# A change to a kernel

A Trainium2 kernel in Tile. Each change is traced through the code before it is run; then its result is given, and at the end why.

## The inputs

From the reference program:

~~~python
kernel_name = 'mk_gnn_resnorm_d1_gnn_r8_42d599'
_drawn_inputs = setup_inputs
def setup_inputs(seed: int=0):
    np.random.seed(seed)
    _w = jnp.asarray
    def _rec_inputs():
        import jax
        import jax.numpy as jnp
        _gk = jax.random.key(seed)
        x = -0.000202 + 1 * jax.random.normal(jax.random.fold_in(_gk, 1), (6250, 128), jnp.float32)
        src = jax.random.randint(jax.random.fold_in(_gk, 2), (100000,), 0, 6250, jnp.int32)
        dst = jnp.minimum((6250 * jax.random.uniform(jax.random.fold_in(_gk, 3), (100000,)) ** 2.0).astype(jnp.int32), 49999)
        _o = jnp.argsort(dst, stable=True)
        src = src[_o]
        dst = dst[_o]
        return (x, src, dst)
    x, src, dst = _rec_inputs()
    def _L0_gnn_setup():
        import jax, jax.numpy as jnp
        import numpy as np
        N_NODES = 6250
        N_EDGES = 100000
        NODE_DIM = 128
        HIDDEN = 256
        def _glorot(key, shape):
            fan_in, fan_out = (shape[0], shape[1])
            lim = np.sqrt(6.0 / (fan_in + fan_out)).astype(np.float32)
            return jax.random.uniform(key, shape, jnp.float32, -lim, lim)
        key = jax.random.key(seed)
        ks = jax.random.split(key, 12)
        node_features = jax.random.normal(ks[0], (N_NODES, NODE_DIM), jnp.float32)
        edge_index = jax.random.randint(ks[1], (2, N_EDGES), 0, N_NODES, jnp.int64)
        return {'node_features': node_features, 'edge_index': edge_index, 'Wm1': _glorot(ks[2], (2 * NODE_DIM, HIDDEN)), 'bm1': jnp.zeros((HIDDEN,), jnp.float32), 'Wm2': _glorot(ks[3], (HIDDEN, HIDDEN)), 'bm2': jnp.zeros((HIDDEN,), jnp.float32), 'Wm3': _glorot(ks[4], (HIDDEN, NODE_DIM)), 'bm3': jnp.zeros((NODE_DIM,), jnp.float32), 'Wn1': _glorot(ks[5], (2 * NODE_DIM, HIDDEN)), 'bn1': jnp.zeros((HIDDEN,), jnp.float32), 'Wn2': _glorot(ks[6], (HIDDEN, NODE_DIM)), 'bn2': jnp.zeros((NODE_DIM,), jnp.float32)}
    _L0_gnn_all = _L0_gnn_setup()
    _L0_gnn_in = {k: v for k, v in _L0_gnn_all.items() if k in ('Wm1', 'bm1', 'Wm2', 'bm2', 'Wm3', 'bm3', 'Wn1', 'bn1', 'Wn2', 'bn2')}
    del _L0_gnn_all
    return {'x': x, 'src': src, 'dst': dst, 'L0_gnn_Wm1': _L0_gnn_in['Wm1'], 'L0_gnn_bm1': _L0_gnn_in['bm1'], 'L0_gnn_Wm2': _L0_gnn_in['Wm2'], 'L0_gnn_bm2': _L0_gnn_in['bm2'], 'L0_gnn_Wm3': _L0_gnn_in['Wm3'], 'L0_gnn_bm3': _L0_gnn_in['bm3'], 'L0_gnn_Wn1': _L0_gnn_in['Wn1'], 'L0_gnn_bn1': _L0_gnn_in['bn1'], 'L0_gnn_Wn2': _L0_gnn_in['Wn2'], 'L0_gnn_bn2': _L0_gnn_in['bn2']}
def setup_inputs(seed=0):
    import zlib
    import numpy as np
    out = dict(_drawn_inputs(seed))
    spreads = {'L0_gnn_bm1': (0.0, 0.79),
     'L0_gnn_bm2': (0.0, 0.382),
     'L0_gnn_bm3': (0.0, 0.382),
     'L0_gnn_bn1': (0.0, 0.1),
     'L0_gnn_bn2': (0.0, 0.1)}
    factors = {}
    for name, (base, spread) in spreads.items():
        noise = np.random.default_rng([zlib.crc32(name.encode()), seed]).standard_normal(out[name].shape)
        drawn = base * np.exp(spread * noise) if base else spread * noise
        out[name] = jnp.asarray(drawn.astype(out[name].dtype))
    for name, factor in factors.items():
        out[name] = (out[name] * factor).astype(out[name].dtype)
    return out
~~~

## The kernel

This version passes the check below. Parts that the changes do not touch are left out, as marked.

~~~python
import math
from contextlib import ExitStack
import concourse.bass as bass
import concourse.tile as tile
from concourse import mybir
from concourse.bass import ds
from concourse.masks import make_identity
from concourse._compat import with_exitstack
F32 = mybir.dt.float32
BF16 = mybir.dt.bfloat16
I32 = mybir.dt.int32
AF = mybir.ActivationFunctionType
ALU = mybir.AluOpType
AX = mybir.AxisListType
ENG = mybir.EngineType
PSUM = bass.MemoryType.PSUM
DRAM = bass.MemoryType.DRAM
P = 128
EPS = 1e-5
NONE = 16384
WN = 32
WB = 21
QUADS = 42
HALVES = 54
PAIRS = 80
XS = 1
B_EARLY = 4
AHEAD = 3
B_FROM = 11
@with_exitstack
def kernel_body(
    ctx: ExitStack,
    tc: tile.TileContext,
    x: bass.AP,
    src: bass.AP,
    dst: bass.AP,
    wm1: bass.AP,
    bm1: bass.AP,
# ... lines 39 to 44 left out
    wn2: bass.AP,
    bn2: bass.AP,
    out: bass.AP,
):
    nc = tc.nc
    N, D = x.shape
    E = src.shape[0]
    H = wm1.shape[1]
    HC = H // P
    GT = 4
    GE = GT * P
    HE = 2 * P
    NG = -(-E // GE)
    NGF = E // GE
    LAST = E - NGF * GE
    LT = -(-LAST // P)
    NT = -(-N // P)
    NTF = N // P
    NPAD = NT * P
    NQ = 2 * WN
    R = NG // 2
# ... lines 66 to 70 left out
    NACC = N + WN
    wide_of = [GT] * (2 * QUADS) + [2] * (2 * (PAIRS - QUADS)) + [1] * (NG - 2 * PAIRS)
    unit_at, units = [], 0
# ... lines 74 to 76 left out
    const = ctx.enter_context(tc.tile_pool(name="const", bufs=1))
    dram = ctx.enter_context(tc.tile_pool(name="dram", bufs=1, space=DRAM))
    srcT = const.tile([P, NG, GT], I32, name="srcT")
    srcX = const.tile([P, 2 * XS, GT], I32, name="srcX")
    srcP = const.tile([P, 4, GT], I32, name="srcP")
    dloc = const.tile([P, NG, GT], F32, name="dloc")
    starts_i = const.tile([WN + 1, NG * GT], I32, name="starts_i")
    tilei, uniti = starts_i[0:1], starts_i[WN:WN + 1]
    morei = const.tile([1, NG], I32, name="morei")
    again_i = const.tile([1, 1], I32, name="again_i")
    x_sb = const.tile([P, NT, D], F32, name="x_sb")
    xT = const.tile([P, NT * P], F32, name="xT")
    acc = const.tile([P, HC + 1, NACC], F32, name="acc")
    atab = dram.tile([NT * P, H], F32, name="atab")
    btab = dram.tile([NPAD, 3, H], BF16, name="btab")
    reltab = dram.tile([2, NG, HE], BF16, name="reltab")
    dpad = dram.tile([NG * GE], I32, name="dpad")
    basetab = dram.tile([NG * GT], F32, name="basetab")
    ident = const.tile([P, P], F32, name="ident")
    make_identity(nc, ident)
    iota_n = const.tile([P, 1, WN], F32, name="iota_n")
    nc.gpsimd.iota(iota_n, pattern=[[0, 1], [1, WN]], base=0, channel_multiplier=0,
                   allow_small_or_imprecise_dtypes=True)
    iota_b = const.tile([P, 1, WN], F32, name="iota_b")
    nc.vector.tensor_copy(iota_b, iota_n)
    nc.vector.memset(iota_b[:, :, WB:], 4.0 * NONE)
    row_i = const.tile([P, 1], I32, name="row_i")
    nc.gpsimd.iota(row_i, pattern=[[0, 1]], base=0, channel_multiplier=1)
    in_pairs = const.tile([R, 1], F32, name="in_pairs")
    in_quads = const.tile([R, 1], F32, name="in_quads")
    in_halves = const.tile([R, 1], F32, name="in_halves")
    for t, n in ((in_pairs, PAIRS), (in_quads, QUADS), (in_halves, HALVES)):
        nc.vector.tensor_scalar(t, row_i[:R], float(n), None, op0=ALU.is_lt)
    NB = 2 * P
    pieces = [(n0, min(n0 + NB, N)) for n0 in range(0, N, NB)]
    def due_row(n1):
        u = math.sqrt(n1 / N)
        return math.ceil((u + 5.5 * math.sqrt(u * (1 - u) / E)) * E / (2 * GE))
    due = [min(due_row(n1), R) for _, n1 in pieces]
    ended = const.tile([R, 1], F32, name="ended")
    nc.vector.memset(ended, 0.0)
    made = const.tile([R, 1], F32, name="made")
    nc.vector.tensor_scalar(made, row_i[:R], float(P), float(-WB - 1), op0=ALU.mult, op1=ALU.add)
    nc.vector.tensor_scalar(made, made, float(B_EARLY * P - WB - 1), float(N - 1), op0=ALU.max, op1=ALU.min)
    p_i = const.tile([P, 1], I32, name="p_i")
    for h in range(2):
        nc.gpsimd.iota(p_i[h * NQ:(h + 1) * NQ, :], pattern=[[0, 1]], base=0, channel_multiplier=1)
    nc.vector.tensor_scalar(p_i, p_i, 43.0, None, op0=ALU.mult)
    nc.vector.tensor_scalar(p_i, p_i, 7, None, op0=ALU.logical_shift_right)
    iota_p = const.tile([P, 1], F32, name="iota_p")
    past = const.tile([P, 1], F32, name="past")
    nc.vector.tensor_copy(iota_p, p_i)
    nc.vector.tensor_scalar(past, iota_p, float(WB), 4.0 * NONE, op0=ALU.is_ge, op1=ALU.mult)
    nc.vector.tensor_add(iota_p, iota_p, past)
    row_of = const.tile([P, 1], F32, name="row_of")
    nc.vector.tensor_copy(row_of, row_i)
    for r in due:
        if r < R:
            nc.vector.scalar_tensor_tensor(ended, row_of[:R], float(r), ended, op0=ALU.is_ge, op1=ALU.add)
    nc.vector.tensor_scalar(ended, ended, float(NB), None, op0=ALU.mult)
    ones3 = const.tile([WN, P], BF16, name="ones3")
    nc.vector.tensor_scalar(ones3, row_of[:WN].to_broadcast([WN, P]), 3.0, None, op0=ALU.is_lt)
    term_of = const.tile([WN, 3], F32, name="term_of")
    for k in range(3):
        nc.vector.tensor_scalar(term_of[:, k:k + 1], row_of[:WN], float(k), None, op0=ALU.is_equal)
    eps = const.tile([P, 1], F32, name="eps")
    nc.vector.memset(eps, EPS)
    zero = const.tile([P, 1], F32, name="zero")
    nc.vector.memset(zero, 0.0)
    def load_rows(eng, t, edges):
        row = 2 * GE
        full = E // row // 16 * 16
        eng.dma_start(t[:full, :], edges[: full * row].rearrange("(r e) -> r e", e=row))
        for r in range(full, R):
            n = min(row, E - r * row)
            eng.dma_start(t[r:r + 1, :n], edges[r * row:r * row + n].rearrange("(r e) -> r e", r=1))
    w1 = const.tile([P, 2, H], F32, name="w1")
    w2 = const.tile([P, HC, H], F32, name="w2")
    w3 = const.tile([P, HC, D], F32, name="w3")
    b1 = const.tile([P, HC], F32, name="b1")
    b2 = const.tile([P, HC], F32, name="b2")
    nb2 = const.tile([P, 1, H], F32, name="nb2")
    b3 = const.tile([P, 1], F32, name="b3")
    b23 = const.tile([P, 1], F32, name="b23")
    bu1 = const.tile([P, HC], F32, name="bu1")
    wu1 = const.tile([P, 2, H], F32, name="wu1")
    wu2 = const.tile([P, HC, D], F32, name="wu2")
    bu2t = const.tile([WN, 1, D], BF16, name="bu2t")
    x_flat = x_sb.rearrange("p t d -> p (t d)")
    NH = GT * (H + 1)
    h2s = [x_flat[:, k * NH:(k + 1) * NH].rearrange("p (j h) -> p j h", j=GT) for k in range(4)]
    SPARE = 4 * NH
    WAIT = 3
    assert SPARE + 2 * 3 * H + 2 * H <= NT * P
    b_rows = x_flat[:, SPARE:SPARE + 2 * 3 * H].bitcast(BF16).rearrange("p (t c h) -> p t c h", t=4, c=3)
    b_rest = x_flat[:, SPARE + 2 * 3 * H:SPARE + 2 * 3 * H + 2 * H].rearrange("p (t h) -> p t h", t=2)
    assert 2 * 4 * NB <= NT * P - SPARE
    def node_part(k, at, n):
        at = SPARE + k % 2 * 4 * NB + at * NB
        return x_flat[:, at:at + n * NB]
    acc_flat = acc.rearrange("p c n -> p (c n)")
    def scratch(at, n, p=P):
        return acc_flat[:p, at:at + n]
    x_rows = [scratch(g * GE, GE).rearrange("p (j d) -> p j d", j=GT) for g in range(2 * XS)]
    x_turned = [scratch((2 * XS + k) * GE, GE) for k in range(2)]
    assert (XS + 1) * 2 * GE <= NACC
    def b_terms(t0, pbt, bt, rest):
        m = min(2, NT - t0)
        i = t0 % 4
        terms = bt[:, i:i + m]
        nc.scalar.copy(terms[:, :, 0], pbt[:, :m])
        nc.vector.tensor_sub(rest[:, :m], pbt[:, :m], terms[:, :, 0])
        nc.scalar.copy(terms[:, :, 1], rest[:, :m])
        nc.vector.tensor_sub(terms[:, :, 2], rest[:, :m], terms[:, :, 1])
        if i + m == 4 or t0 + m == NT:
            n0 = (t0 - i) * P
            nc.sync.dma_start(btab[n0:n0 + (i + m) * P].rearrange("(p i) c h -> p i c h", p=P), bt[:, :i + m])
    edge = ExitStack()
    ld = edge.enter_context(tc.tile_pool(name="ld", bufs=4, side="right"))
    with tc.tile_pool(name="prep", bufs=1) as prep, tc.tile_pool(name="pp", bufs=3, space=PSUM) as pp, tc.tile_pool(
        name="pb", bufs=5, space=PSUM
    ) as pb:
        AT = 2 * NACC
# ... lines 200 to 204 left out
        HEAD = 2 * XS * GT
        src_h = prep.tile([HEAD, P], I32, name="src_h")
        src_hf = prep.tile([HEAD, P], F32, name="src_hf")
# ... lines 208 to 233 left out
        RT = 2 * GT
        lm = prep.tile([R, RT], F32, name="lm")
        least = lm
        most = prep.tile([R, RT], F32, name="most")
        span_i = prep.tile([R, RT], I32, name="span_i")
        more = prep.tile([R, 2, RT], F32, name="more")
        offs = prep.tile([R, 2, RT], F32, name="offs")
        first_of = prep.tile([R, RT], F32, name="first_of")
        worst = prep.tile([R, 2, 2], F32, name="worst")
        ints = prep.tile([R, RT + 2], I32, name="ints")
        def by_tile(ap):
            return ap.rearrange("r (k e) -> r k e", e=P)
# ... lines 246 to 304 left out
            def row_of_table(ap, n, k):
                return ap[:, :n * k].rearrange("o (r k) -> o r k", k=k)
# ... lines 307 to 320 left out
        BLOCKS = -(-NT // 4)
        def heads():
            ph = pp.tile([P, HEAD], F32, name="ph", tag="pp")
            nc.tensor.transpose(ph, src_hf, ident[:HEAD, :HEAD])
            nc.vector.tensor_copy(srcX.rearrange("p g j -> p (g j)"), ph)
            for g in range(2 * XS):
                for j in range(GT):
                    nc.gpsimd.indirect_dma_start(
                        out=x_rows[g][:, j, :], out_offset=None, in_=x[:, :],
                        in_offset=bass.IndirectOffsetOnAxis(ap=srcX[:, g, j:j + 1], axis=0))
        def products(t0, m, k):
            pbt = pb.tile([P, 2, H], F32, name="pbt")
            for a in range(m):
                nc.tensor.matmul(pbt[:, a, :], xT[:, (t0 + a) * P:(t0 + a + 1) * P], w1[:, k, :],
                                 start=True, stop=True)
            return pbt
        def a_table(t0, copy, rows):
            m = min(2, NT - t0)
            copy(rows[:, t0 % 4:t0 % 4 + m], products(t0, m, 0)[:, :m])
        def a_store(t0, rows):
            m = min(4, NT - t0)
            nc.sync.dma_start(atab[t0 * P:(t0 + m) * P, :].rearrange("(p i) h -> p i h", p=P), rows[:, :m])
        def turn(t0):
            m = min(4, NT - t0)
            pt = pp.tile([P, 4, P], F32, name="pt", tag="pp")
            for i in range(m):
                n = min(P, N - (t0 + i) * P)
                nc.tensor.transpose(pt[:, i, :n], x_sb[:n, t0 + i, :], ident[:n, :n])
            w = min(m * P, N - t0 * P)
            nc.scalar.copy(xT[:, t0 * P:t0 * P + w], pt.rearrange("p i n -> p (i n)")[:, :w])
        def columns(s):
            ps = pp.tile([P, GT, R], F32, name="ps", tag="pp")
            pd = pp.tile([P, GT, R], F32, name="pd", tag="pp")
            for j in range(GT):
                nc.tensor.transpose(ps[:, j, :], src_f[:, s * GE + j * P:s * GE + (j + 1) * P], ident[:R, :R])
            for j in range(GT):
                nc.tensor.transpose(pd[:, j, :], dst_f[:, s, j * P:(j + 1) * P], ident[:R, :R])
            nc.vector.tensor_copy(srcT.rearrange("p (r s) j -> p s j r", s=2)[:, s], ps)
            nc.scalar.copy(dloc.rearrange("p (r s) j -> p s j r", s=2)[:, s], pd)
# ... lines 360 to 362 left out
        for i in range(BLOCKS):
            tiles = range(4 * i, min(4 * i + 4, NT), 2)
            rows = ld.tile([P, GT, H], F32, name="rows")
# ... lines 366 to 376 left out
        for _ in work:
            pass
        nc.vector.tensor_scalar(nb2, nb2, -1.0, None, op0=ALU.mult)
        for t0 in range(0, B_EARLY, 2):
            b_terms(t0, products(t0, 2, 1), b_rows, b_rest)
    def late_loads():
        nc.sync.dma_start(w3, wm3.rearrange("(k p) h -> p k h", p=P))
        nc.sync.dma_start(wu1, wn1.rearrange("(k p) h -> p k h", p=P))
        with nc.allow_non_contiguous_dma(reason="a bias, one value a partition"):
            nc.sync.dma_start(b2, bm2.rearrange("(c p) -> p c", p=P))
            nc.sync.dma_start(b3, bm3.rearrange("(c p) -> p c", p=P))
            nc.sync.dma_start(bu1, bn1.rearrange("(c p) -> p c", p=P))
        nc.sync.dma_start(wu2, wn2.rearrange("(k p) h -> p k h", p=P))
    with edge, tc.tile_pool(name="wk", bufs=2) as wk, tc.tile_pool(
        name="p1", bufs=2, space=PSUM
    ) as p1, tc.tile_pool(name="p2", bufs=4, space=PSUM) as p2:
        h2s.append(wk.tile([P, GT, H + 1], F32, name="h2_more", bufs=1))
        for t in h2s:
            nc.vector.memset(t[:, :, H:], 1.0)
        def bank():
            return p2.tile([P, 2, H], F32, name="bank")
        def flat_bank():
            return bank().rearrange("p t h -> p (t h)")
        def gather(idx):
            ag = ld.tile([P, GT, H], F32, name="rows")
            for j in range(GT):
                nc.gpsimd.indirect_dma_start(
                    out=ag[:, j, :], out_offset=None, in_=atab[:, :],
                    in_offset=bass.IndirectOffsetOnAxis(ap=idx[:, j:j + 1], axis=0))
            return ag
        halves = [slice(h * NQ, (h + 1) * NQ) for h in range(2)]
        def fetch(firsts, nk):
            bw = ld.tile([P, 2, H], BF16, name="terms", bufs=6)
            for j in range(0, len(firsts), 2 // nk):
                terms = btab[ds(firsts[j], WB + 1)].rearrange("n c h -> (n c) h")
                nc.sync.dma_start(bw[halves[j // 2], j % 2, :], terms[:NQ])
            return bw
        def places(q):
            rb = ld.tile([P, 4, HE], BF16, name="places", bufs=2)
            for h, half in enumerate(halves):
                rows = reltab[h, 4 * q:4 * q + 4].rearrange("(o g) e -> o g e", o=1)
                nc.sync.dma_start(rb[half], rows.to_broadcast([NQ, 4, HE]))
            return rb
        def hot_rows(rb):
            oht = wk.tile([P, 2, HE], BF16, name="oht")
            nc.vector.tensor_scalar(oht, rb, iota_p, None, op0=ALU.is_equal)
            return oht
        def hot_nodes(dl, ng, iota):
            oh = wk.tile([P, 2, GT, WN], F32, name="oh", bufs=6)
            nc.vector.tensor_tensor(oh[:, :ng].rearrange("p g j n -> p (g j) n"),
                                    iota.to_broadcast([P, ng * GT, WN]),
                                    dl.rearrange("p (j o) -> p j o", o=1).to_broadcast([P, ng * GT, WN]),
                                    op=ALU.is_equal)
            return oh
        def x_turn(g):
            px, xt = flat_bank(), x_turned[g % 2]
            for j in range(GT):
                nc.tensor.transpose(px[:, j * P:(j + 1) * P], x_rows[g][:, j, :], ident)
            (nc.scalar.copy if g % 2 else nc.vector.tensor_copy)(xt, px)
            return xt
        def first_layer(ag, bw, oht, nt, nk, xt=None):
            nh = nt // 2
            ph = p1.tile([P, 2, HC, HE], F32, name="ph")
            for c in range(HC):
                if xt is not None:
                    for h in range(nh):
                        nc.tensor.matmul(ph[:, h, c, :], w1[:, 0, c * P:(c + 1) * P], xt[:, h * HE:(h + 1) * HE],
                                         start=(c == 0), stop=False, skip_group_check=True)
                    continue
                for u in range(GT):
                    for h in range(nh):
                        nc.tensor.matmul(ph[:, h, c, u * NQ:(u + 1) * NQ], ag[halves[h], u, c * P:(c + 1) * P],
                                         ident[halves[h], halves[h]], is_transpose=True,
                                         start=(c == 0 and u == 0), stop=False, skip_group_check=True)
            n = HE // nk
            for c in range(HC):
                for k in range(nk):
                    for h in range(nh):
                        nc.tensor.matmul(ph[:, h, c, k * n:(k + 1) * n], bw[halves[h], k, c * P:(c + 1) * P],
                                         oht[halves[h], k * n:(k + 1) * n], start=False, stop=True,
                                         skip_group_check=True)
            h1 = wk.tile([P, HC, GE], F32, name="h1", bufs=3)
            for c in range(HC):
                nc.scalar.activation(h1[:, c, :nh * HE].rearrange("p (h e) -> p h e", h=nh), ph[:, :nh, c, :],
                                     AF.Relu, bias=b1[:, c:c + 1])
            return h1
        def second_layer(h1, h2, nt):
            for j0 in range(0, nt, 2):
                ph2 = bank()
                for j in range(j0, j0 + 2):
                    for c in range(HC):
                        nc.tensor.matmul(ph2[:, j - j0, :], h1[:, c, j * P:(j + 1) * P],
                                         w2[:, c, :], start=(c == 0), stop=(c == HC - 1))
                nc.vector.tensor_tensor(h2[:, j0:j0 + 2, :H], ph2, nb2.to_broadcast([P, 2, H]), op=ALU.max)
        def sums(banks):
            pgs = []
            for windows in banks:
                pg = flat_bank()
                for t in range(max(map(len, windows))):
                    for w, tiles in enumerate(windows):
                        oh, h2 = tiles[t]
                        nc.tensor.matmul(pg[w * WN:(w + 1) * WN, :H + 1], oh, h2, start=(t == 0),
                                         stop=(t == len(tiles) - 1), skip_group_check=True)
                pgs.append(pg)
            return pgs
        def part_of(pgs, nts):
            part = wk.tile([P, 2, H + 1], F32, name="part", bufs=1)
            for i, (pg, nt) in enumerate(zip(pgs, nts)):
                nc.scalar.copy(part[:nt * WN, i], pg[:nt * WN, :H + 1])
            return part
        def turned(part, nts):
            pts = [flat_bank()[:, :2 * (HC + 1) * NQ].rearrange("p (g c q) -> p g c q", g=2, q=NQ) for _ in range(2)]
            for i, nt in enumerate(nts):
                for c in range(HC + 1):
                    for h in range(nt // 2):
                        rows = (part[halves[h], i, c * P:(c + 1) * P] if c < HC
                                else part[halves[h], i, H:].to_broadcast([NQ, P]))
                        nc.tensor.matmul(pts[h][:, i, c, :], rows, ident[halves[h], halves[h]], is_transpose=True,
                                         start=True, stop=True, skip_group_check=True)
            return pts
        def add_up(pts, firsts, nts):
            for h in range(2):
                for i in range(len(nts)):
                    for j in range(2 * h, min(2 * h + 2, nts[i])):
                        window = acc[:, :, ds(firsts[i][j], WN)]
                        k = j % 2 * WN
                        nc.vector.tensor_add(window, window, pts[h][:, i, :, k:k + WN])
        def load_bases(ap, n, engine):
            _, firsts = nc.values_load_multi_w_load_instructions(
                ap[:, :n], engines=(engine,), min_val=0, max_val=N - 1,
                skip_runtime_bounds_check_because="the least of a window's destinations, or that "
                "and further windows, held to the nodes")
            return list(firsts)
        NP = NG // 2
        NTS = [GT if g < NGF else LT for g in range(NG)]
        st = {}
        def nk_of(g):
            return 1 if g < 2 * HALVES else 2
        def make_hot(p):
            ohts[p] = hot_rows(rels[p // 2][:, 2 * (p % 2):2 * (p % 2) + 2])
            ohs[p] = hot_nodes(dloc[:, 2 * p:2 * p + 2, :].rearrange("p g j -> p (g j)"), 2, iota_n)
        def units_of(g):
            q, n = g // 2, wide_of[g]
            tiles = [(ohs[q][:, g % 2, j, :], h2s[g % len(h2s)][:, j, :]) for j in range(NTS[g])]
            return [tiles[j:j + n] for j in range(0, NTS[g], n)]
        PIECE = -(-NACC // 8)
        clears = [acc[:, c, k * PIECE:min((k + 1) * PIECE, NACC)] for c in reversed(range(HC + 1)) for k in range(8)]
        def clear(n):
            for k in range(n):
                if k % 2:
                    nc.scalar.copy(clears[0], zero.to_broadcast(list(clears[0].shape)))
                else:
                    nc.vector.memset(clears[0], 0.0)
                clears.pop(0)
        def shape_of(k):
            w = pieces[k][1] - pieces[k][0]
            n = max(1, w // P)
            return w, n, w // n
        def strided(ap, k):
            w, n, r = shape_of(k)
            return ap.rearrange("p (n i) -> p i n", i=n)
        def x_of(k):
            n0, n1 = pieces[k]
            if n1 - n0 < NB:
                return xT[:, n0:n1]
            at = n0 // (2 * NB) * 2 * NB
            half = slice((n0 - at) // 4, (n0 - at) // 4 + P // 2)
            return xT[:, at:at + 2 * NB].rearrange("p (j i n) -> p i n j", j=2, i=2)[:, :, half]
        def rows_of(tab, k):
            n0, n1 = pieces[k]
            return tab[n0:n1, :].rearrange("(p i) d -> p i d", i=shape_of(k)[1])
        def node_sums(k):
            n0, n1 = pieces[k]
            w, n, r = shape_of(k)
            xr = wk.tile([P, 2, D], F32, name="xr")
            nc.sync.dma_start(xr[:r, :n], rows_of(x, k))
            pmt = flat_bank()
            for c in range(HC):
                nc.tensor.matmul(pmt[:, :w], w3[:, c, :], acc[:, c, n0:n1], start=(c == 0), stop=(c == HC - 1))
            agg, rc = node_part(k, 0, 1)[:, :w], node_part(k, 1, 1)[:, :w]
            nc.vector.tensor_scalar_max(rc, acc[:, HC, n0:n1], 1.0)
            nc.vector.reciprocal(rc, rc)
            by_i = agg.rearrange("p (i n) -> p i n", i=n)
            nc.vector.scalar_tensor_tensor(by_i, strided(acc[:, HC, n0:n1], k), b23, strided(pmt[:, :w], k),
                                           op0=ALU.mult, op1=ALU.add)
            nc.vector.tensor_mul(by_i, by_i, strided(rc, k))
            return agg, xr
        def node_hidden(k, agg, xr):
            w, n, r = shape_of(k)
            put = bank()
            for c in range(HC):
                here = put[:, c, :w]
                if n == 2:
                    here = here.rearrange("p (i n j) -> p i n j", i=2, j=2)
                nc.tensor.matmul(here, wu1[:, 0, c * P:(c + 1) * P], x_of(k), start=(c == 0), stop=False,
                                 skip_group_check=True)
            u = node_part(k, 2, 2).rearrange("p (c n) -> p c n", c=HC)
            for c in range(HC):
                nc.tensor.matmul(put[:, c, :w], wu1[:, 1, c * P:(c + 1) * P], agg, start=False, stop=True,
                                 skip_group_check=True)
            for c in range(HC):
                nc.scalar.activation(u[:, c, :w], put[:, c, :w], AF.Relu, bias=bu1[:, c:c + 1])
            return u, xr
        def node_rows(k, u, xr):
            w, n, r = shape_of(k)
            pot = flat_bank().rearrange("p (i d) -> p i d", d=D)
            nc.tensor.matmul(pot[:r, :n], ones3[:, :r], bu2t.to_broadcast([WN, n, D]), start=True, stop=False,
                             skip_group_check=True)
            for i in range(n):
                for c in range(HC):
                    nc.tensor.matmul(pot[:r, i, :], u[:, c, i * P:i * P + r], wu2[:, c, :],
                                     start=False, stop=(c == HC - 1), skip_group_check=True)
            y = wk.tile([P, 2, D], F32, name="y")
            nc.vector.scalar_tensor_tensor(y[:r, :n], xr[:r, :n], 2.0, pot[:r, :n], op0=ALU.mult, op1=ALU.add)
            stats = wk.tile([P, 2, 6], F32, name="stats")
            mv = wk.tile([P, 2, 2], F32, name="mv")
            for i in range(n):
                nc.vector.bn_stats(stats[:r, i, :], y[:r, i, :])
                nc.vector.bn_aggr(mv[:r, i, :], stats[:r, i, :])
            sd = wk.tile([P, 2], F32, name="sd")
            nc.scalar.activation(sd[:r, :n], mv[:r, :n, 1], AF.Sqrt, bias=eps[:r])
            rs = wk.tile([P, 2], F32, name="rs")
            nc.vector.reciprocal(rs[:r, :n], sd[:r, :n])
            sh = wk.tile([P, 2], F32, name="sh")
            nc.vector.scalar_tensor_tensor(sh[:r, :n], mv[:r, :n, 0], -1.0, rs[:r, :n], op0=ALU.mult, op1=ALU.mult)
            for i in range(n):
                nc.scalar.activation(y[:r, i, :], y[:r, i, :], AF.Identity, bias=sh[:r, i:i + 1], scale=rs[:r, i:i + 1])
            return y
        def node_store(k, y):
            w, n, r = shape_of(k)
            nc.sync.dma_start(rows_of(out, k), y[:r, :n, :])
        def sources(g):
            return srcP[:, g % 4, :] if g > AHEAD else srcT[:, g, :]
        ohs, ohts, rels, jobs = {}, {}, {}, {}
        for g in range(0, 2 * QUADS, 4):
            jobs[g + 3 + WAIT] = range(g, g + 4)
        for g in range(2 * QUADS, 2 * PAIRS, 2):
            jobs[g + 1 + WAIT] = range(g, g + 2)
        for g in range(2 * PAIRS, NG):
            jobs[g + WAIT] = [g]
        B_STEPS = B_FROM + 2 * (NT - B_EARLY) + 2
        added = {g: at + 1 for at, gs in jobs.items() for g in gs}
        begins, step = {}, B_STEPS
        for k, r in enumerate(due):
            step = max(step, max(added[g] for g in range(min(2 * r, NG))))
            begins[step] = k
            step += 2
        assert max(begins) < NG + 5
        hidden, ended_rows, stores = None, None, None
        turning = None
        rels[0] = places(0)
        xts = {0: x_turn(0)}
        make_hot(0)
        for i in range(NG + 10):
            if i == 20:
                late_loads()
                none = wk.tile([16, (NG * GE - E) // 16 + 1], I32, name="none", bufs=1)
                nc.vector.memset(none, NONE)
                nc.sync.dma_start(dpad[E - 16:].rearrange("(p e) -> p e", p=16), none)
                nc.sync.dma_start(dpad[:E].rearrange("(p e) -> p e", p=16), dst.rearrange("(p e) -> p e", p=16))
                bu2 = wk.tile([WN, D], F32, name="bu2", bufs=1)
                bu2_terms = wk.tile([WN, 3, D], BF16, name="bu2_terms", bufs=1)
                nc.sync.dma_start(bu2, bn2.rearrange("(o h) -> o h", o=1).to_broadcast([WN, D]))
            if i < NG:
                bw = fetch(load_bases(tilei[0:1, i * GT:(i + 1) * GT], NTS[i], ENG.SP), nk_of(i))
                if i % 4 == 0 and i + 4 < NG:
                    rels[i // 4 + 1] = places(i // 4 + 1)
                st[i] = dict(bw=bw, ag=gather(sources(i)) if i >= 2 * XS else None)
            g = i - 2
            if g < 0:
                continue
            if turning:
                part, gs, nw = turning
                firsts = load_bases(uniti[0:1, unit_at[gs[0]]:unit_at[gs[0]] + nw], nw, ENG.DVE)
                add_up(turned(part, [nw]), [firsts], [nw])
                turning = None
            if g < NG:
                s = st[g]
                s["h1"] = first_layer(s.pop("ag"), s.pop("bw"), ohts[g // 2][:, g % 2], NTS[g], nk_of(g),
                                      xts.pop(g, None))
                if g + 1 < 2 * XS:
                    xts[g + 1] = x_turn(g + 1)
                if g % 2 == 0 and g + 2 < NG:
                    make_hot(g // 2 + 1)
            if AHEAD < g + AHEAD < NG:
                nc.scalar.copy(srcP[:, (g + AHEAD) % 4, :], srcT[:, g + AHEAD, :])
            if g in jobs:
                gs = jobs.pop(g)
                units_now = [w for k in gs for w in units_of(k)]
                turning = part_of(sums([units_now]), [len(units_now)]), gs, len(units_now)
            if 0 <= g - 1 < NG:
                second_layer(st.pop(g - 1)["h1"], h2s[(g - 1) % len(h2s)], NTS[g - 1])
            if stores:
                node_store(*stores)
            stores = ended_rows and (ended_rows[0], node_rows(*ended_rows))
            ended_rows = hidden and (hidden[0], *node_hidden(*hidden))
            hidden = None
            if g in begins:
                hidden = begins[g], *node_sums(begins[g])
            if g < 6:
                clear(4)
            t0 = B_EARLY + (g - B_FROM) // 2
            if g >= B_FROM and (g - B_FROM) % 4 == 0 and t0 < NT:
                pbt = bank()
                for a in range(min(2, NT - t0)):
                    nc.tensor.matmul(pbt[:, a, :], xT[:, (t0 + a) * P:(t0 + a + 1) * P], w1[:, 1, :],
                                     start=True, stop=True)
                b_terms(t0, pbt, b_rows, b_rest)
            if g == 60:
                most_more = wk.tile([1, 1], F32, name="most_more", bufs=1)
                nc.vector.tensor_reduce(most_more, morei, AX.X, ALU.max)
                nc.vector.tensor_scalar(again_i, most_more, 1.0, None, op0=ALU.min)
                pb3 = bank().rearrange("p t h -> p (t h)")[:, :1]
                for c in range(HC):
                    nc.tensor.matmul(pb3, w3[:, c, :], b2[:, c:c + 1], start=(c == 0), stop=(c == HC - 1))
                nc.vector.tensor_add(b23, b3, pb3)
                for c in range(3):
                    nc.vector.tensor_copy(bu2_terms[:, c], bu2)
                    nc.vector.tensor_sub(bu2, bu2, bu2_terms[:, c])
                nc.vector.tensor_scalar(bu2t[:, 0], bu2_terms[:, 0], term_of[:, :1], None, op0=ALU.mult)
                for c in (1, 2):
                    nc.vector.scalar_tensor_tensor(bu2t[:, 0], bu2_terms[:, c], term_of[:, c:c + 1], bu2t[:, 0],
                                                   op0=ALU.mult, op1=ALU.add)
        assert not st and not jobs and not turning and not clears and not xts
        assert not hidden and not ended_rows and not stores
        turns.close()
        order.close()
        dpad_row = dpad.rearrange("(o e) -> o e", o=1)
        again = nc.values_load(
            again_i[0:1, 0:1], min_val=0, max_val=1,
            skip_runtime_bounds_check_because="0 or 1, by its computation")
        with tc.For_i(0, again, 1):
            with tc.For_i(0, NG, 1) as g:
                more = nc.values_load(
                    morei[0:1, ds(g, 1)], min_val=0, max_val=N // 16,
                    skip_runtime_bounds_check_because="the difference of two nodes over 16")
                dcol = wk.tile([P, GT], I32, name="dcol", bufs=1)
                bcol = wk.tile([P, GT], F32, name="bcol", bufs=1)
                dl = wk.tile([P, GT], F32, name="dl", bufs=1)
                db = wk.tile([P, HE], I32, name="db", bufs=1)
                with nc.allow_non_contiguous_dma(reason="a destination a partition"):
                    nc.sync.dma_start(dcol, dpad[ds(g * GE, GE)].rearrange("(j p) -> p j", p=P))
                for h, half in enumerate(halves):
                    nc.sync.dma_start(db[half], dpad_row[:, ds(g * GE + h * HE, HE)].to_broadcast([NQ, HE]))
                nc.sync.dma_start(bcol, basetab.rearrange("(o t) -> o t", o=1)[:, ds(g * GT, GT)].to_broadcast([P, GT]))
                nc.vector.tensor_sub(dl, dcol, bcol)
                with tc.For_i(0, more, 1):
                    idx = wk.tile([P, GT], I32, name="idx")
                    nc.vector.tensor_copy(idx, srcT[:, ds(g, 1), :].rearrange("p o j -> p (o j)"))
                    pbc = wk.tile([P, 2], F32, name="pbc")
                    for h, half in enumerate(halves):
                        nc.vector.tensor_scalar(pbc[half], bcol[half, 2 * h:2 * h + 2], iota_p[half], None, op0=ALU.add)
                    ti = wk.tile([1, GT], I32, name="ti")
                    nc.vector.tensor_scalar_min(ti, tilei[0:1, ds(g * GT, GT)], float(N - 1))
                    ag, bw = gather(idx), fetch(load_bases(ti, GT, ENG.SP), 2)
                    oht = wk.tile([P, 2, HE], BF16, name="oht")
                    for k in range(2):
                        nc.vector.tensor_scalar(oht[:, 0, k * P:(k + 1) * P], db[:, k * P:(k + 1) * P], pbc[:, k:k + 1],
                                                None, op0=ALU.is_equal)
                    oh = hot_nodes(dl, 1, iota_b)
                    h1 = first_layer(ag, bw, oht[:, 0], GT, 2)
                    second_layer(h1, h2s[0], GT)
                    part = part_of(sums([[[(oh[:, 0, j, :], h2s[0][:, j, :])] for j in range(GT)]]), [GT])
                    add_up(turned(part, [GT]), [load_bases(ti, GT, ENG.DVE)], [GT])
                    for t, by in ((tilei[0:1, ds(g * GT, GT)], float(WB)), (bcol, float(WB)), (dl, -float(WB))):
                        nc.vector.tensor_scalar(t, t, by, None, op0=ALU.add)
            for k in range(len(pieces)):
                node_store(k, node_rows(k, *node_hidden(k, *node_sums(k))))
_INS = ['x', 'src', 'dst', 'L0_gnn_Wm1', 'L0_gnn_bm1', 'L0_gnn_Wm2', 'L0_gnn_bm2', 'L0_gnn_Wm3',
        'L0_gnn_bm3', 'L0_gnn_Wn1', 'L0_gnn_bn1', 'L0_gnn_Wn2', 'L0_gnn_bn2']
_OUTS = [((6250, 128), 'float32')]
def kernel(**inputs):
# ... lines 749 to 752 left out
    from concourse.bass_utils import run_bass_kernel_spmd as _run
    nc = _bacc.Bacc("TRN2", target_bir_lowering=False, num_devices=1)
    arrays, args = {}, []
    for name in _INS:
        a = _np.ascontiguousarray(inputs[name])
        arrays[f"in_{name}_dram"] = a
        args.append(nc.dram_tensor(f"in_{name}_dram", a.shape, _mybir.dt.from_np(a.dtype), kind="ExternalInput").ap())
    for i, (shape, dtype) in enumerate(_OUTS):
        dt = _mybir.dt.from_np(_np.dtype(dtype))
        args.append(nc.dram_tensor(f"out_{i}_dram", shape, dt, kind="ExternalOutput").ap())
# ... lines 763 to 768 left out
~~~

## The check

Each version is built for the chip and then run in the instruction-level simulator with its race detector on. The run must end, and the outputs must be finite and agree with the reference within bounds. A version can fail by a data race, a semaphore race, a deadlock, NaN or inf, wrong values, a read of memory that it has not written, or a refusal by the build. The simulator fills memory that was never written with NaN and refuses most reads of bytes that still belong to an earlier tile. Tile gives a tile its slot at its first write; tiles of one tag take their slots in the order in which the code first writes them, while other ready work may be reordered; a deadlock over slots is found when the kernel is built.

## Change 1, to the kernel above

~~~diff
--- before.py
+++ after.py
@@ -25,8 +25,7 @@
 PAIRS = 80
 XS = 1
 B_EARLY = 4
-AHEAD = 3
-B_FROM = 11
+B_FROM = 10
 @with_exitstack
 def kernel_body(
     ctx: ExitStack,
@@ -116,7 +115,7 @@
     ended = const.tile([R, 1], F32, name="ended")
     nc.vector.memset(ended, 0.0)
     made = const.tile([R, 1], F32, name="made")
-    nc.vector.tensor_scalar(made, row_i[:R], float(P), float(-WB - 1), op0=ALU.mult, op1=ALU.add)
+    nc.vector.tensor_scalar(made, row_i[:R], float(P), float(-5 * P - WB - 1), op0=ALU.mult, op1=ALU.add)
     nc.vector.tensor_scalar(made, made, float(B_EARLY * P - WB - 1), float(N - 1), op0=ALU.max, op1=ALU.min)
     p_i = const.tile([P, 1], I32, name="p_i")
     for h in range(2):
@@ -166,7 +165,6 @@
     NH = GT * (H + 1)
     h2s = [x_flat[:, k * NH:(k + 1) * NH].rearrange("p (j h) -> p j h", j=GT) for k in range(4)]
     SPARE = 4 * NH
-    WAIT = 3
     assert SPARE + 2 * 3 * H + 2 * H <= NT * P
     b_rows = x_flat[:, SPARE:SPARE + 2 * 3 * H].bitcast(BF16).rearrange("p (t c h) -> p t c h", t=4, c=3)
     b_rest = x_flat[:, SPARE + 2 * 3 * H:SPARE + 2 * 3 * H + 2 * H].rearrange("p (t h) -> p t h", t=2)
@@ -545,24 +543,24 @@
         def rows_of(tab, k):
             n0, n1 = pieces[k]
             return tab[n0:n1, :].rearrange("(p i) d -> p i d", i=shape_of(k)[1])
-        def node_sums(k):
+        def node_stage(k, apart):
             n0, n1 = pieces[k]
             w, n, r = shape_of(k)
             xr = wk.tile([P, 2, D], F32, name="xr")
             nc.sync.dma_start(xr[:r, :n], rows_of(x, k))
+            agg, rc = node_part(k, 0, 1)[:, :w], node_part(k, 1, 1)[:, :w]
+            nc.vector.tensor_scalar_max(rc, acc[:, HC, n0:n1], 1.0)
+            nc.vector.reciprocal(rc, rc)
+            if apart:
+                yield
             pmt = flat_bank()
             for c in range(HC):
                 nc.tensor.matmul(pmt[:, :w], w3[:, c, :], acc[:, c, n0:n1], start=(c == 0), stop=(c == HC - 1))
-            agg, rc = node_part(k, 0, 1)[:, :w], node_part(k, 1, 1)[:, :w]
-            nc.vector.tensor_scalar_max(rc, acc[:, HC, n0:n1], 1.0)
-            nc.vector.reciprocal(rc, rc)
             by_i = agg.rearrange("p (i n) -> p i n", i=n)
             nc.vector.scalar_tensor_tensor(by_i, strided(acc[:, HC, n0:n1], k), b23, strided(pmt[:, :w], k),
                                            op0=ALU.mult, op1=ALU.add)
             nc.vector.tensor_mul(by_i, by_i, strided(rc, k))
-            return agg, xr
-        def node_hidden(k, agg, xr):
-            w, n, r = shape_of(k)
+            yield
             put = bank()
             for c in range(HC):
                 here = put[:, c, :w]
@@ -576,9 +574,7 @@
                                  skip_group_check=True)
             for c in range(HC):
                 nc.scalar.activation(u[:, c, :w], put[:, c, :w], AF.Relu, bias=bu1[:, c:c + 1])
-            return u, xr
-        def node_rows(k, u, xr):
-            w, n, r = shape_of(k)
+            yield
             pot = flat_bank().rearrange("p (i d) -> p i d", d=D)
             nc.tensor.matmul(pot[:r, :n], ones3[:, :r], bu2t.to_broadcast([WN, n, D]), start=True, stop=False,
                              skip_group_check=True)
@@ -595,86 +591,107 @@
                 nc.vector.bn_aggr(mv[:r, i, :], stats[:r, i, :])
             sd = wk.tile([P, 2], F32, name="sd")
             nc.scalar.activation(sd[:r, :n], mv[:r, :n, 1], AF.Sqrt, bias=eps[:r])
+            if apart:
+                yield
             rs = wk.tile([P, 2], F32, name="rs")
             nc.vector.reciprocal(rs[:r, :n], sd[:r, :n])
             sh = wk.tile([P, 2], F32, name="sh")
             nc.vector.scalar_tensor_tensor(sh[:r, :n], mv[:r, :n, 0], -1.0, rs[:r, :n], op0=ALU.mult, op1=ALU.mult)
             for i in range(n):
                 nc.scalar.activation(y[:r, i, :], y[:r, i, :], AF.Identity, bias=sh[:r, i:i + 1], scale=rs[:r, i:i + 1])
-            return y
-        def node_store(k, y):
-            w, n, r = shape_of(k)
+            yield
             nc.sync.dma_start(rows_of(out, k), y[:r, :n, :])
         def sources(g):
-            return srcP[:, g % 4, :] if g > AHEAD else srcT[:, g, :]
+            return srcP[:, g % 4, :] if g == 4 or (g > 4 and g % 2) else srcT[:, g, :]
+        def pace(g):
+            return srcP[:, g % 4, :], srcT[:, g, :]
         ohs, ohts, rels, jobs = {}, {}, {}, {}
         for g in range(0, 2 * QUADS, 4):
-            jobs[g + 3 + WAIT] = range(g, g + 4)
-        for g in range(2 * QUADS, 2 * PAIRS, 2):
-            jobs[g + 1 + WAIT] = range(g, g + 2)
-        for g in range(2 * PAIRS, NG):
-            jobs[g + WAIT] = [g]
+            jobs[g + 6] = range(g, g + 4)
+        for g in range(2 * QUADS, NG, 2):
+            jobs[g + 4] = range(g, g + 2)
         B_STEPS = B_FROM + 2 * (NT - B_EARLY) + 2
-        added = {g: at + 1 for at, gs in jobs.items() for g in gs}
+        added = {g: at + 2 for at, gs in jobs.items() for g in gs}
         begins, step = {}, B_STEPS
         for k, r in enumerate(due):
             step = max(step, max(added[g] for g in range(min(2 * r, NG))))
             begins[step] = k
             step += 2
-        assert max(begins) < NG + 5
-        hidden, ended_rows, stores = None, None, None
+        assert max(begins) < NG + 7
+        nodes, terms = [], {}
+        def late_weights():
+            late_loads()
+            none = wk.tile([16, (NG * GE - E) // 16 + 1], I32, name="none", bufs=1)
+            nc.vector.memset(none, NONE)
+            nc.sync.dma_start(dpad[E - 16:].rearrange("(p e) -> p e", p=16), none)
+            nc.sync.dma_start(dpad[:E].rearrange("(p e) -> p e", p=16), dst.rearrange("(p e) -> p e", p=16))
+            nc.sync.dma_start(bu2, bn2.rearrange("(o h) -> o h", o=1).to_broadcast([WN, D]))
+        def made_weights():
+            most_more = wk.tile([1, 1], F32, name="most_more", bufs=1)
+            nc.vector.tensor_reduce(most_more, morei, AX.X, ALU.max)
+            nc.vector.tensor_scalar(again_i, most_more, 1.0, None, op0=ALU.min)
+            pb3 = bank().rearrange("p t h -> p (t h)")[:, :1]
+            for c in range(HC):
+                nc.tensor.matmul(pb3, w3[:, c, :], b2[:, c:c + 1], start=(c == 0), stop=(c == HC - 1))
+            nc.vector.tensor_add(b23, b3, pb3)
+            for c in range(3):
+                nc.vector.tensor_copy(bu2_terms[:, c], bu2)
+                nc.vector.tensor_sub(bu2, bu2, bu2_terms[:, c])
+            nc.vector.tensor_scalar(bu2t[:, 0], bu2_terms[:, 0], term_of[:, :1], None, op0=ALU.mult)
+            for c in (1, 2):
+                nc.vector.scalar_tensor_tensor(bu2t[:, 0], bu2_terms[:, c], term_of[:, c:c + 1], bu2t[:, 0],
+                                               op0=ALU.mult, op1=ALU.add)
         turning = None
         rels[0] = places(0)
         xts = {0: x_turn(0)}
         make_hot(0)
-        for i in range(NG + 10):
-            if i == 20:
-                late_loads()
-                none = wk.tile([16, (NG * GE - E) // 16 + 1], I32, name="none", bufs=1)
-                nc.vector.memset(none, NONE)
-                nc.sync.dma_start(dpad[E - 16:].rearrange("(p e) -> p e", p=16), none)
-                nc.sync.dma_start(dpad[:E].rearrange("(p e) -> p e", p=16), dst.rearrange("(p e) -> p e", p=16))
-                bu2 = wk.tile([WN, D], F32, name="bu2", bufs=1)
-                bu2_terms = wk.tile([WN, 3, D], BF16, name="bu2_terms", bufs=1)
-                nc.sync.dma_start(bu2, bn2.rearrange("(o h) -> o h", o=1).to_broadcast([WN, D]))
-            if i < NG:
-                bw = fetch(load_bases(tilei[0:1, i * GT:(i + 1) * GT], NTS[i], ENG.SP), nk_of(i))
-                if i % 4 == 0 and i + 4 < NG:
-                    rels[i // 4 + 1] = places(i // 4 + 1)
-                st[i] = dict(bw=bw, ag=gather(sources(i)) if i >= 2 * XS else None)
-            g = i - 2
+        for g in range(-4, NG + 14, 2):
+            for i in range(g + 4, min(g + 6, NG)):
+                terms[i] = fetch(load_bases(tilei[0:1, i * GT:(i + 1) * GT], NTS[i], ENG.SP), nk_of(i))
+            if g < -2:
+                continue
+            if (g + 2) % 4 == 0 and g + 6 < NG:
+                rels[(g + 6) // 4] = places((g + 6) // 4)
+            for i in range(g + 2, min(g + 4, NG)):
+                st[i] = dict(ag=gather(sources(i)) if i >= 2 * XS else None)
             if g < 0:
                 continue
             if turning:
-                part, gs, nw = turning
-                firsts = load_bases(uniti[0:1, unit_at[gs[0]]:unit_at[gs[0]] + nw], nw, ENG.DVE)
-                add_up(turned(part, [nw]), [firsts], [nw])
+                part, gs, nws = turning
+                firsts = [load_bases(uniti[0:1, unit_at[k]:unit_at[k] + n], n, ENG.DVE) for k, n in zip(gs, nws)]
+                add_up(turned(part, nws), firsts, nws)
                 turning = None
-            if g < NG:
-                s = st[g]
-                s["h1"] = first_layer(s.pop("ag"), s.pop("bw"), ohts[g // 2][:, g % 2], NTS[g], nk_of(g),
-                                      xts.pop(g, None))
-                if g + 1 < 2 * XS:
-                    xts[g + 1] = x_turn(g + 1)
-                if g % 2 == 0 and g + 2 < NG:
-                    make_hot(g // 2 + 1)
-            if AHEAD < g + AHEAD < NG:
-                nc.scalar.copy(srcP[:, (g + AHEAD) % 4, :], srcT[:, g + AHEAD, :])
+            for k in range(g, min(g + 2, NG)):
+                s = st[k]
+                s["h1"] = first_layer(s.pop("ag"), terms.pop(k), ohts[k // 2][:, k % 2], NTS[k], nk_of(k),
+                                      xts.pop(k, None))
+                if k + 1 < 2 * XS:
+                    xts[k + 1] = x_turn(k + 1)
+                if k == 2:
+                    nc.scalar.copy(*pace(5))
+            if g + 2 < NG:
+                make_hot(g // 2 + 1)
             if g in jobs:
                 gs = jobs.pop(g)
-                units_now = [w for k in gs for w in units_of(k)]
-                turning = part_of(sums([units_now]), [len(units_now)]), gs, len(units_now)
-            if 0 <= g - 1 < NG:
-                second_layer(st.pop(g - 1)["h1"], h2s[(g - 1) % len(h2s)], NTS[g - 1])
-            if stores:
-                node_store(*stores)
-            stores = ended_rows and (ended_rows[0], node_rows(*ended_rows))
-            ended_rows = hidden and (hidden[0], *node_hidden(*hidden))
-            hidden = None
-            if g in begins:
-                hidden = begins[g], *node_sums(begins[g])
+                if gs[0] < 2 * PAIRS:
+                    gs = [gs]
+                else:
+                    gs = [[k] for k in gs]
+                units_now = [[w for k in ks for w in units_of(k)] for ks in gs]
+                nws = [len(u) for u in units_now]
+                turning = part_of(sums(units_now), nws), [ks[0] for ks in gs], nws
+            for k in (g, g + 1):
+                if 0 <= k - 1 < NG:
+                    second_layer(st.pop(k - 1)["h1"], h2s[(k - 1) % len(h2s)], NTS[k - 1])
+                if k % 2 == 0 and 2 <= k and k + 5 < NG:
+                    nc.vector.tensor_copy(*pace(k + 5))
+                if k == 1:
+                    nc.vector.tensor_copy(*pace(4))
+                if k in begins:
+                    nodes.append(node_stage(begins[k], begins[k] + 2 < len(pieces)))
+                nodes = [stage for stage in nodes if next(stage, nodes) is not nodes]
             if g < 6:
-                clear(4)
+                clear(8)
             t0 = B_EARLY + (g - B_FROM) // 2
             if g >= B_FROM and (g - B_FROM) % 4 == 0 and t0 < NT:
                 pbt = bank()
@@ -682,23 +699,14 @@
                     nc.tensor.matmul(pbt[:, a, :], xT[:, (t0 + a) * P:(t0 + a + 1) * P], w1[:, 1, :],
                                      start=True, stop=True)
                 b_terms(t0, pbt, b_rows, b_rest)
+            if g == 18:
+                bu2 = wk.tile([WN, D], F32, name="bu2", bufs=1)
+                bu2_terms = wk.tile([WN, 3, D], BF16, name="bu2_terms", bufs=1)
+                late_weights()
             if g == 60:
-                most_more = wk.tile([1, 1], F32, name="most_more", bufs=1)
-                nc.vector.tensor_reduce(most_more, morei, AX.X, ALU.max)
-                nc.vector.tensor_scalar(again_i, most_more, 1.0, None, op0=ALU.min)
-                pb3 = bank().rearrange("p t h -> p (t h)")[:, :1]
-                for c in range(HC):
-                    nc.tensor.matmul(pb3, w3[:, c, :], b2[:, c:c + 1], start=(c == 0), stop=(c == HC - 1))
-                nc.vector.tensor_add(b23, b3, pb3)
-                for c in range(3):
-                    nc.vector.tensor_copy(bu2_terms[:, c], bu2)
-                    nc.vector.tensor_sub(bu2, bu2, bu2_terms[:, c])
-                nc.vector.tensor_scalar(bu2t[:, 0], bu2_terms[:, 0], term_of[:, :1], None, op0=ALU.mult)
-                for c in (1, 2):
-                    nc.vector.scalar_tensor_tensor(bu2t[:, 0], bu2_terms[:, c], term_of[:, c:c + 1], bu2t[:, 0],
-                                                   op0=ALU.mult, op1=ALU.add)
-        assert not st and not jobs and not turning and not clears and not xts
-        assert not hidden and not ended_rows and not stores
+                made_weights()
+        assert not st and not jobs and not turning and not clears and not xts and not terms
+        assert not nodes
         turns.close()
         order.close()
         dpad_row = dpad.rearrange("(o e) -> o e", o=1)
@@ -741,7 +749,8 @@
                     for t, by in ((tilei[0:1, ds(g * GT, GT)], float(WB)), (bcol, float(WB)), (dl, -float(WB))):
                         nc.vector.tensor_scalar(t, t, by, None, op0=ALU.add)
             for k in range(len(pieces)):
-                node_store(k, node_rows(k, *node_hidden(k, *node_sums(k))))
+                for _ in node_stage(k, False):
+                    pass
 _INS = ['x', 'src', 'dst', 'L0_gnn_Wm1', 'L0_gnn_bm1', 'L0_gnn_Wm2', 'L0_gnn_bm2', 'L0_gnn_Wm3',
         'L0_gnn_bm3', 'L0_gnn_Wn1', 'L0_gnn_bn1', 'L0_gnn_Wn2', 'L0_gnn_bn2']
 _OUTS = [((6250, 128), 'float32')]
~~~

### Trace

1. Hunks in order.
- `AHEAD` and `WAIT` go; `B_FROM` becomes 10.
- `made` is lowered by 5*P. It caps window starts for `btab`.
- `node_sums`, `node_hidden`, `node_rows` and `node_store` become the generator `node_stage(k, apart)`. It touches tags `xr`, `y`, `stats`, `mv`, `sd`, `rs`, `sh` and `bank`, plus the node parts in `x_flat`.
- `sources(g)` reads `srcP[:, g % 4]` only for g = 4 and odd g above 4. `pace(g)` names that copy's two operands.
- `jobs`, `added` and the bound on `begins` are renumbered.
- The i = 20 and g = 60 blocks become `late_weights` and `made_weights`.
- The main loop steps g by 2 from -4. It touches tags `terms` (6), `rows` (4), `places` (2), `oht` (2), `oh` (6), `h1` (3), the five `h2s` and `part` (1).
- The tail loop drains `node_stage(k, False)`.

2. Constants. E = 100000 and GE = 512 give NGF = 195, NG = 196, LAST = 160, LT = 2, R = 98, NT = 49. Outer g takes -4, -2, 0, ..., 208.

3. Do six `terms` slots hold? `for i in range(g + 4, min(g + 6, NG))` fetches 0,1 at g=-4, 2,3 at g=-2 and 4,5 at g=0. That makes six live. The first layers of 0 and 1 run in g=0, so 6,7 at g=2 find those slots released. The last fetch, 194,195, is at g=190. This holds.

4. Do four `rows` slots hold? Outer 0 gathers 2,3. Outer 2 gathers 4,5 with 2,3 still unread, making four. Outer 4 gathers 6,7 into the slots of 2,3, read in outer 2. The slot count holds.

5. Is `btab` written before each fetch? The stores come at g = 14, 22, 30, ..., 94 and end with g = 98 for tile 48. A fetch for row r runs at outer 2r-4, and `made` limits its last row to max(4, r-5) tiles. For r=10 (g=16) that is 5 tiles against 8 stored. For r=18 (g=32) it is 13 against 16 after the g=30 store. For r=54 (g=104) it is 49 after g=98. How `made` enters the bases is in left-out lines. The typical destination is about 0.65 r², far under that limit anyway. Nothing fails here.

6. Are rels and one-hots in time? `places` gives rels[1] at g=-2 and rels[2] at g=2. rels[2] takes the slot of rels[0], whose last reader is `make_hot(1)` at g=0. At g=186 rels[48] covers groups 192 to 195. `oht` for pair g/2+1 is made after both first layers of pair g/2, so two slots suffice.

7. Do jobs meet live `h2s`? A quad at G runs at outer G+6. The second layers issued by then reach group G+4 (outer G+4 issues G+3 and G+4). Those are five groups in five slots, and G+5 overwrites slot G%5 only after `sums`. The `oh` pairs alive are G/2 to G/2+4, five of six. From 84 on, `jobs[g + 4]` needs g+1, issued in outer g+2. Keys 86 and 88 do not collide.

8. Two banks of sums from group 160: `gs = [[k] for k in gs]` gives nws [4,4], and [4,2] at the end. `part` has a second dimension of 2. `turned` uses 2*3*64 = 384 columns of a 512-column bank. The shapes hold.

9. Now the index copies. The reader is `st[i] = dict(ag=gather(sources(i)) ...)` for i = g+2, g+3. The writers are three:
- `if k == 1: nc.vector.tensor_copy(*pace(4))`
- `if k == 2: nc.scalar.copy(*pace(5))`
- `if k % 2 == 0 and 2 <= k and k + 5 < NG: nc.vector.tensor_copy(*pace(k + 5))`

Is each slot written before its gather? By hand:
- Outer 0: gathers 2 and 3, both from `srcT`. At k=1 `pace(4)` writes srcP slot 0. The k=2 line is not reached, because k is 0 or 1.
- Outer 2: the gathers of 4 and 5 come first. Gather 4 reads slot 0, which is written. Gather 5 has g > 4 and odd, so it reads `srcP[:, 1, :]`. After that, in the first-layer loop, k=2 issues `pace(5)` into slot 1. At k=2 of the second loop `pace(7)` writes slot 3.
- Outer 4: gather 7 reads slot 3, written in outer 2. `pace(9)` then writes slot 1.
- Outer 6: gather 9 reads slot 1, written. The steady state is one outer step ahead.

Only group 5 reads ahead of its writer.

10. Could another write fill slot 1 earlier? `srcP` is a const tile with slots 0 to 3. The printed lines write it only through `pace`, and the old code wrote it only through the removed `nc.scalar.copy(srcP[:, (g + AHEAD) % 4, :], ...)`. The old first write of slot 1 was also for group 5, at g=2 before the gather at i=5 (g=3). `columns` writes `srcT` and `dloc`, and `heads` writes `srcX`. No printed prep line fills `srcP`.

11. Could the scheduler move the copy ahead of the gather? Dependencies follow code order: the gather reads slot 1 and the later copy is a write after read, so the copy is held behind it. The gather's four `IndirectOffsetOnAxis(ap=idx[:, j:j + 1])` operands thus use never-written int32 bytes as row numbers into `atab`. The tile itself already has an address from `pace(4)`, so the slot exists but these 16 bytes per partition are unwritten.

12. Remaining places. In `node_stage` with `apart`, piece k starts at s, computes agg at s+1, hidden at s+2, rows at s+3, and stores at s+5. Piece k+2 rewrites the same node part at s+4 or later, after the reads at s+3. `xr` and `y` keep at most two live. The closure over `bu2` is bound at g=18, before `late_weights` is called. `added` with at+2 follows `add_up`, which runs in the outer step after the job. Last start is under NG+7 = 203, so its last step, s+3 at most 205, is inside the loop's k up to 209. No fault is found here.

13. Weighing: the only fault is group 5's gather reading srcP slot 1 before its first write. It is met in outer step 2 on every schedule and every input. The forecast is a read of unwritten memory; out-of-range indices from those bytes would belong to the same class.

Verdict before the run: it reads memory that it has not written, or goes out of bounds (chance of passing: 4 in 100).

### Result

The version read memory that it had not written, or went out of bounds.

~~~text
RuntimeError: Attempt to read data for sbuf tensor srcP_62 (id: 8) accessed memory that's uninitialized
~~~

## Trying a fix

Steps 9 to 11 found this fault: `srcP_62` in the message is the tile `srcP`, and the likely uninitialized bytes are slot 1, read for group 5. A repair must write that slot by outer step 0; `if k == 1` keeps the paced copy and its engine.

~~~diff
--- before.py
+++ after.py
@@ -668,5 +668,5 @@
                 if k + 1 < 2 * XS:
                     xts[k + 1] = x_turn(k + 1)
-                if k == 2:
+                if k == 1:
                     nc.scalar.copy(*pace(5))
             if g + 2 < NG:
~~~

With `k == 1`, slot 1 is written in outer step 0, before group 5's gather in outer step 2; `pace(9)` comes in outer step 4, after that gather. Slots 0 and 3 already have their writes in time. No tile or slot is added. The copy no longer follows the first layer of group 2; gather 5 now waits for this copy, and it still waits for its `rows` slot. A fault later in the loop could still have been hidden. Chance of passing: 85 in 100.

The patched version passed the check.

The patched version passed: group 5's gather now follows its index copy in code order. The patch cures the fault; it was not run on a chip. It gives up placing that copy after group 2's first layer. "A repair must write that slot by outer step 0" is too strong: a copy early in outer step 2, ahead of the gathers, or `sources(5)` returning `srcT[:, 5, :]`, would also do.

## Why change 1 failed

Outside a run-time loop, a read of a tile's bytes gets only what writes earlier in code order left there, and the check refuses a read like this one, of memory that the version has not written. A dependency on a later write only holds that write back. Before change 1, the copy for group 5 was issued at `g` = 2 and its gather at `i` = 5, which is `g` = 3.

On a chip (not run), by the code, four stale int32 values per partition would become row numbers into `atab`, so group 5 would get arbitrary rows or out-of-range indices.

The trace in hindsight. The forecast was right, and by the real cause. Step 9 decided it, by listing the three `pace` writers against the gathers; step 10 excluded other printed writers and step 11 excluded a rescue by reordering. The slot counts of steps 3 and 4, the job keys of step 7 and the `btab` stores of step 5 (`g` = 14 to 98) recount correctly. Step 10 rests partly on left-out preparation lines, which the message bears out. Step 5 rests on the left-out use of `made`; the failing run does not settle it, and the patched version, which keeps those lines, only shows that the check accepts them. The trace named no second fault, and the passing run showed none.

To carry over. When a software pipeline is regrouped or reordered, tabulate from its first step, until the pattern repeats, which copy fills each staging slot and which gather reads it. Check especially any item whose copy has its own special-case line.
